# A change to a kernel

A Trainium2 kernel in raw Bass. Each change is traced through the code before it is run; then its result is given, and at the end why.

## The inputs

From the reference program:

~~~python
kernel_name = 'mk_seq_preln_d2_jaxref_r4_3c6320'
~~~

The reference program's inputs, by name, type and shape:

~~~text
L0_attn_x: float32 [16, 512, 256]
L0_attn_Wq: float32 [256, 256]
L0_attn_bq: float32 [256]
L0_attn_Wk: float32 [256, 256]
L0_attn_Wv: float32 [256, 256]
L0_attn_bv: float32 [256]
L0_attn_Wo: float32 [256, 256]
L0_attn_bo: float32 [256]
L0_ffn_w1_w: float32 [1024, 256]
L0_ffn_w1_s: float32 [1024]
L0_ffn_w2_w: float32 [1024, 256]
L0_ffn_w2_s: float32 [1024]
L0_ffn_h1_w: float32 [1024, 1024]
L0_ffn_h1_s: float32 [1024]
L0_ffn_h2_w: float32 [1024, 1024]
L0_ffn_h2_s: float32 [1024]
L0_ffn_w3_w: float32 [256, 1024]
L0_ffn_w3_s: float32 [256]
L1_attn_w_q: float32 [256, 256]
L1_attn_b_q: float32 [256]
L1_attn_w_k: float32 [256, 256]
L1_attn_b_k: float32 [256]
L1_attn_w_v: float32 [256, 256]
L1_attn_b_v: float32 [256]
L1_attn_w_out: float32 [256, 256]
L1_attn_b_out: float32 [256]
L1_ffn_weight: float32 [256, 256]
L1_ffn_aux_weight1: float32 [256, 256]
L1_ffn_aux_weight2: float32 [256, 256]
L1_ffn_bias: float32 [256]
~~~

## The kernel

This version passes the check below. Parts that the changes do not touch are left out, as marked.

~~~python
from collections import namedtuple
from contextlib import ExitStack
import numpy as np
import concourse.bass as bass
from concourse import mybir
F32 = mybir.dt.float32
F32R = mybir.dt.float32r
U16 = mybir.dt.uint16
I32 = mybir.dt.int32
ALU = mybir.AluOpType
ACT = mybir.ActivationFunctionType
AX = mybir.AxisListType
P = 128
D = 256
KD = D // P
HID = 1024
KH = HID // P
S = 512
NB = S // P
T = 16
HEAD = 16
HT = S // 2
HB = HT // P
PAIRS = KH // 2
SLOTS = 4
WHOLES = 2
# ... lines 27 to 43 stand in the diff
    "CST": STATS,
    "CNO": {"xn_ready": NB},
    "CQ": {"key_bias": 2},
    "CB": {"bias_added": 1},
    "DST": STATS,
# ... lines 49 to 59 left out
    "CP": {"att_fill": 1, "prob_hi_ready": 1},
    "CO": {"att_fill": 1, "inverse": 1},
    "CF": {"att_fill": 2, "tanh_done": 2, "out_ready": 1},
    "LT": {"att_fill": 2, "xt_hi_ready": 2},
# ... lines 64 to 70 stand in the diff
    "WIDE": {},
    "FA": {"att_fill": 1},
    "TA0": {},
    "TA1": {"fold_hi": 1},
    "TA2": {"fold_hi": 1},
# ... lines 76 to 80 left out
RING_OF = {"": "att_fill", "a": "att_fill", "p": "att_fill", "m": "att_fill", "n": "att_fill", "c": "att_fill", "d": "ffn_fill", "f": "ffn_fill"}
NOT_SEMAPHORES = {"ffn_fill", "att_fill", "a_tile"}
LATE = "ln_stats ln_pow xn_ready key_bias bias_added xt_hi_ready v_hi_ready z_hi_ready row_max exp_bias prob_hi_ready inverse tanh_done out_ready".split()
def own_name(name, who):
# ... lines 85 to 91 stand in the diff
    for word in plan.split():
        who, _, name = word.rpartition(":")
        kind = name.rstrip("0123456789")
        digits = name[len(kind):]
        steps.append((kind, int(digits) if digits else 0, who))
# ... lines 97 to 103 stand in the diff
    return [s for s in PLAN if s[2] in whose]
CHECKED = ["w12", "h1", "h2", "w3"]
def total(steps):
    out = {}
# ... lines 108 to 113 left out
class Counts:
    def __init__(self, start, rate=None, it=None):
        self.now, self.rate, self.it = dict(start), rate or {}, it
        self.seen = {}
    def value(self, name, k=0):
        v = self.now.get(name, 0) + k
        r = self.rate.get(name, 0)
        return v if self.it is None or not r else self.it * r + v
    def bank(self, ring, k):
        v = self.now.get(ring, 0) + k
        n, r = v // RING + 1, self.rate.get(ring, 0) // RING
        return v % RING, (n if self.it is None or not r else self.it * r + n)
    def ago(self, ring, kind, j, late=False):
        return self.seen[kind, j, late].get(ring, 0) - self.now.get(ring, 0)
# ... lines 128 to 133 left out
        other.seen = dict(self.seen)
        return other
STAGE_OF = {"AST": "A", "BST": "B", "CST": "C", "DST": "C", "ES": "E"}
def stage_of(step):
    return "E" if step[2] == "d" else STAGE_OF[step[0]]
def before(value):
# ... lines 140 to 146 stand in the diff
BODY = PLAN
END = steps_from("""
# ... lines 149 to 155 stand in the diff
    "FIRST": None,
    "BODY": None,
    "END": None,
}
# ... lines 160 to 174 left out
def build(nc, a):
    with ExitStack() as ctx:
# ... lines 177 to 186 left out
        w3 = sb("w3", [P, KH, D], F32R)
# ... lines 188 to 196 left out
        wf = hi_lo("wf", [P, KD, D])
# ... lines 198 to 202 left out
        bv_row, bo_row, s3_row, bout_row, fb_row, u_row = (rows[:, r, :] for r in range(6))
        ident = sb("ident", [P, P])
        ones = sb("ones", [P, P])
        head_mask = sb("head_mask", [P, P])
        x = sb("x", [P, SLOTS, NB, D])
        xn_b = sb("xn_b", [P, HB, D])
        half_hi = sb("half_hi", [P, KD, HT], F32R)
        half_lo = sb("half_lo", [P, KD, HT], F32R)
        act0_hi = sb("act0_hi", [P, KH, HT], F32R)
        squares_at = -(-nc.sbuf_base // 32) * 32
        act_hi = [act0_hi, sb("act1_hi", [P, KH, HT], F32R)]
# ... lines 214 to 216 left out
        whole = sb("whole", [P, WHOLES, 2, HT])
        w_tmp = xn_b
        xn = sb("xn", [P, NB, D])
        silu_q = xn[:].rearrange("p (k b) d -> p k (b d)", k=KD)
        xt = hi_lo("xt", [P, KD, S])
        qz_hi = sb("qz_hi", [P, KD, S], F32R)
# ... lines 223 to 228 stand in the diff
        staged_at = -(-nc.sbuf_base // 32) * 32
        staged = sb("staged", [P, 4, KD, D])
        values = [nc.alloc_sbuf_tensor_at("values_hi", [P, NB, D], F32R, offset=staged_at), m_parts[:].rearrange("p h k d -> p (h k) d")]
        prob_t = [nc.alloc_sbuf_tensor_at(f"prob_t_{part}", [P, NB, P], F32R, offset=staged_at + 4 * P * NB * n)
# ... lines 233 to 250 left out
        def late(name, shape, at, dt=F32R):
# ... lines 252 to 259 left out
        late_end = late("end", [P, NB, D], 9 * NB * D, F32)
        late_end_t = [late(f"end_t_{part}", [P, KD, S], (10 + n) * NB * D) for n, part in enumerate(("hi", "lo"))]
# ... lines 262 to 270 left out
        w_bounced = [[sem(f"{n}_bounced{half}") for half in range(2)] for n in CHECKED]
        w_loaded = [[sem(f"{n}_loaded{half}") for half in range(2)] for n in CHECKED]
# ... lines 273 to 286 left out
        def steps_of(part, steps, counts, slots, order):
            at = {}
# ... lines 289 to 291 left out
            for step, piece in order or [(step, "") for step in steps]:
                here = at[step][0] if piece == "a" else at[step].pop(0)
# ... lines 294 to 318 left out
        def wait(eng, which, value):
            if value is not None and not (isinstance(value, int) and value <= 0):
                eng.wait_ge(which, value)
# ... lines 322 to 328 left out
        def to_fill(eng, c, ring, k):
            b, n = c.bank(ring, k)
            wait(eng, taken[ring][b], before(n))
            return banks[ring][b], full[ring][b]
        def filled(eng, c, ring, k):
            b, n = c.bank(ring, k)
            eng.wait_ge(full[ring][b], n)
            return banks[ring][b], taken[ring][b]
        def wait_taken(eng, c, ring, k):
            b, n = c.bank(ring, k)
# ... lines 339 to 344 stand in the diff
            halves = checked[j // 10].bitcast(U16).rearrange("p (n h) -> p n h", h=2)[:, :, 0]
            piece = halves[:, j % 10 * LOOK:(j % 10 + 1) * LOOK]
            return piece[:, :SQUARED], piece[:, SQUARED:]
        row2 = lambda row: row[:, None, :].broadcast_to([P, 2, D])
# ... lines 349 to 354 left out
        def _(sp):
            sp.dma_start(x[:, 0], x_in[0]).then_inc(x_loaded[0], 16)
            sp.dma_start(raw_wkv[:, :, 0:D], km("wk0T")).then_inc(a_loaded, 16)
            sp.dma_start(raw_wkv[:, :, D:2 * D], km("wv0T")).then_inc(a_loaded, 16)
            sp.dma_start(raw_wq, km("wq0T")).then_inc(q_loaded, 16)
            sp.dma_start(rows[:, 0:5, :], a["rows"][None].broadcast_to([P, 5, D])).then_inc(small_loaded, 16)
# ... lines 361 to 367 left out
            def part_of(name, half):
                rows_of = a[name].shape[0]
                return slice(0, rows_of) if half is None else slice(half * rows_of // 2, (half + 1) * rows_of // 2)
            def bounce(layer, name, half=None):
                piece = part_of(name, half)
                sp.dma_start(a["scratch_" + name][piece], a[name][piece]).then_inc(w_bounced[layer][half or 0], 16)
            def land(layer, name, tile, half=None, sem_of=None):
                source = a["scratch_" + name][part_of(name, half)].rearrange("(k p) n -> p k n", p=P)
                sp.dma_start(tile.bitcast(F32), source).then_inc(w_loaded[layer][half or sem_of or 0], 16)
# ... lines 377 to 392 stand in the diff
            bounce(3, "w3T")
            sp.wait_ge(w_bounced[2][1], 16)
            land(2, "h2T", h2[:, KH // 2:], 1)
# ... lines 396 to 405 left out
            for t in range(T - SLOTS):
                sp.wait_ge(s["out_ready"], t + 1)
# ... lines 408 to 410 left out
            for t in range(T - SLOTS, T):
                if t == T - 1:
                    for b in range(NB):
                        sp.wait_ge(s["late_out_ready"], b + 1)
                        sp.dma_start(x_out[t][:, b], x[:, t % SLOTS, b]).then_inc(x_stored, 16)
                else:
                    sp.wait_ge(s["out_ready"], t + 1)
                    sp.dma_start(x_out[t], x[:, t % SLOTS]).then_inc(x_stored, 16)
            sp.wait_ge(x_stored, 16 * (T - 1 + NB))
        @block.gpsimd
        def _(pool):
            pool.memset(ident[:], 0.0).then_inc(consts, 1)
            pool.memset(head_mask[:], 1.0).then_inc(consts, 1)
            pool.memset(ones[:], 1.0).then_inc(consts, 1)
# ... lines 425 to 434 left out
            def add_bias(c, own, xs, bias_row):
                pool.wait_ge(small_loaded, 16 * 3)
                wait_apart(pool, s[own.own + "xn_ready"], c.value(own.own + "xn_ready"))
# ... lines 438 to 444 left out
            def part(step, c, slots):
                kind, j, who = step
                own = own_of[who]
                if kind == "ES":
# ... lines 449 to 458 stand in the diff
                    add_bias(c, own, x[:, slots[who]], bo_row if kind == "AB" else bout_row)
                elif kind == "U":
                    n = c.now.get("ffn_ready", 0)
                    pool.wait_ge(s["hi_ready"], c.value("hi_ready", 1))
                    blocks = slice(2 * j, 2 * j + 2)
                    pool.tensor_tensor(act_lo[0][:, blocks], whole[:, n % WHOLES], act_hi[0][:, blocks].bitcast(F32),
                                       ALU.subtract).then_inc(s["ffn_ready"], 1)
                elif kind == "CF":
                    for g in range(2):
                        wait_apart(pool, s[own.own + "tanh_done"], c.value(own.own + "tanh_done", g + 1))
                        xs = x[:, slots[who], 2 * g:2 * g + 2, :]
                        last = pool.tensor_tensor(xs, xs, own.kv_b[:, 2 * g:2 * g + 2, :], ALU.add)
                    last.then_inc(s[own.own + "out_ready"], 1)
            walk(part, POOL_ORDERS)
        @block.vector
        def _(dve):
# ... lines 475 to 488 left out
            def normalise(c, own, xs, out, stage, nb):
                dve.wait_ge(s[own.own + "ln_pow"], c.value(own.own + "ln_pow"))
                for b in range(nb):
                    dve.tensor_scalar(out[:, b, :], xs[:, b, :], mv_of[stage][:, b, 0:1],
                                      rstd_of[stage][:, b:b + 1], ALU.subtract, ALU.mult).then_inc(s[own.own + "xn_ready"], 1)
            def part(step, c, slots, share=""):
                kind, j, who = step
                own = own_of[who]
                if kind == "AST":
                    n = c.value("a_tile")
                    dve.wait_ge(x_loaded[n % SLOTS], 16 * (n // SLOTS + 1))
                    statistics(c, own, x[:, slots[who]], "A", NB, share)
                elif kind == "CST":
# ... lines 502 to 507 stand in the diff
                    dve.wait_ge(s[own.own + "xn_ready"], c.value(own.own + "xn_ready"))
                    for b in range(NB):
                        last = dve.tensor_tensor_reduce(own.kv_b[:, b, :], own.xn[:, b, :], u_row, 1.0, 0.0,
                                                        ALU.mult, ALU.add, own.cq[:, 0, b:b + 1])
# ... lines 512 to 519 left out
                elif kind == "ES":
                    b, n = c.bank(own.ring, c.ago(own.ring, "CO", j, True))
                    dve.wait_ge(taken[own.ring][b], n)
                    dve.bn_stats(st[:, j, :], x[:, slots[who], j, :]).then_inc(s["late_ln_stats"], 1)
# ... lines 524 to 528 left out
                elif kind == "EN":
                    dve.wait_ge(s["late_ln_pow"], c.value("late_ln_pow"))
                    dve.tensor_scalar(own.xn[:, j, :], x[:, slots[who], j, :], mv_of["E"][:, j, 0:1],
                                      rstd_of["E"][:, j:j + 1], ALU.subtract, ALU.mult).then_inc(s["late_xn_ready"], 1)
                elif kind == "ET":
                    bank, out = filled(dve, c, own.ring, 0)
                    dve.wait_ge(s["late_xt_hi_ready"], c.value("late_xt_hi_ready", 1))
# ... lines 536 to 543 stand in the diff
                        b, n = c.bank("att_fill", c.ago("att_fill", "AO", 0) + 1)
                        wait_apart(dve, taken["att_fill"][b], n)
                    statistics(c, own, xs[:, HB * j:HB * j + HB], "B", HB)
# ... lines 547 to 557 stand in the diff
                                c.value(own.own + "xn_ready", c.ago(own.own + "xn_ready", norm, 0, who == "d") + NB))
                    wait(dve, s["xt_lo_ready"], c.value("xt_lo_ready"))
                    for there in range(P // 2 if share == "b" else 0, P // 2 if share == "a" else P, SQ):
                        for here in range(0, P, SQ):
                            into = turned[there:there + SQ].rearrange("p k (b n) -> p b k n", b=NB)
# ... lines 563 to 567 left out
                elif kind == "TL":
                    for k in range(KD):
                        dve.wait_ge(s["xt_hi_ready"], c.value("xt_hi_ready", c.ago("xt_hi_ready", "T", 0) + k + 1))
                        dve.tensor_tensor(own.xt[1][:, k, :], turned[:, k, :], own.xt[0][:, k, :].bitcast(F32),
                                          ALU.subtract).then_inc(s["xt_lo_ready"], 1)
                elif kind == "BT":
# ... lines 574 to 579 stand in the diff
                    bank, out = filled(dve, c, "ffn_fill", 1)
                    wait(dve, s["ffn_ready"], c.value("ffn_ready", 1 - WHOLES))
                    for o in range(2):
                        last = dve.scalar_tensor_tensor(whole[:, n % WHOLES, o, :], two(bank)[:, o, :],
                                                        scales[:, 1, 2 * j + o:2 * j + o + 1],
                                                        gated[:, j % 2, o, :], ALU.mult, ALU.mult)
                    last.then_inc(out, 1)
                    wait_taken(dve, c, "ffn_fill", 1)
# ... lines 588 to 601 stand in the diff
                elif kind == "AKV":
                    if j == 0 and c.it is None:
                        dve.wait_ge(small_loaded, 16 * 3)
                    if j == 0:
                        wait(dve, s[own.own + "out_ready"], c.value(own.own + "out_ready"))
                    dve.wait_ge(s["k_silu"], c.value("k_silu", 1))
                    bank, out = filled(dve, c, "att_fill", 0)
                    dve.tensor_tensor(kv_b[:, j, :], bank[:, D:2 * D], bv_row, ALU.add).then_inc(out, 1)
                    dve.tensor_scalar(xn[:, j, :], xn[:, j, :], 1.0, None, ALU.add).then_inc(s["phik_ready"], 1)
                elif kind == "AQ":
                    for k in range(KD):
# ... lines 613 to 616 left out
                        dve.scalar_tensor_tensor(qz[1][:, k, :], silu_q[:, k, :], 1.0, qz[0][:, k, :].bitcast(F32),
                                                 ALU.add, ALU.subtract).then_inc(s["phiq_ready"], 1)
                elif kind == "SCALE":
                    dve.tensor_scalar(scaled_bq[:], cols[:, 0, :], HEAD ** -0.25, None, ALU.mult).then_inc(wide, 1)
                elif kind == "AS":
# ... lines 622 to 624 left out
                    dve.tensor_tensor(kv[:], four(bank)[:, 0:2, :], head_mask[:, None, :].broadcast_to([P, 2, P]),
                                      ALU.mult).then_inc(out, 1)
                elif kind == "AM":
                    bank, out = filled(dve, c, "att_fill", 0)
                    dve.wait_ge(s["m_hi_ready"], c.value("m_hi_ready", 1))
                    dve.tensor_tensor(m_sb[1], two(bank), m_sb[0].bitcast(F32), ALU.subtract).then_inc(out, 1)
                elif kind == "CZ":
                    for k in range(KD):
                        bank, out = filled(dve, c, own.ring, k)
                        dve.wait_ge(s[own.own + "z_hi_ready"], c.value(own.own + "z_hi_ready", k + 1))
                        dve.scalar_tensor_tensor(own.qz[1][:, k, :], bank[:], z_bias[:, k:k + 1],
                                                 own.qz[0][:, k, :].bitcast(F32), ALU.add, ALU.subtract).then_inc(out, 1)
                elif kind == "AO":
                    dve.wait_ge(s[own.own + "bias_added"], c.value(own.own + "bias_added"))
                    for g in range(2):
                        bank, out = filled(dve, c, "att_fill", g)
                        xs = x[:, slots[who], 2 * g:2 * g + 2, :]
                        dve.tensor_tensor(xs, two(bank), xs, ALU.add).then_inc(out, 1)
                elif kind == "CV":
                    for g in range(2):
                        bank, out = filled(dve, c, own.ring, g)
                        dve.wait_ge(s[own.own + "v_hi_ready"], c.value(own.own + "v_hi_ready", g + 1))
                        blocks = slice(2 * g, 2 * g + 2)
                        dve.tensor_tensor(own.values[1][:, blocks, :], two(bank), own.values[0][:, blocks, :].bitcast(F32),
                                          ALU.subtract).then_inc(out, 1)
# ... lines 650 to 654 left out
                elif kind == "CS":
                    bank, _ = filled(dve, c, own.ring, 0)
# ... lines 657 to 659 left out
                    dve.scalar_tensor_tensor(own.sm[:, 1, q], own.sm[:, 0, q], own.cq[:, 1, q], own.cq[:, 1, q],
                                             ALU.add, ALU.subtract).then_inc(s[own.own + "row_max"], 1)
# ... lines 662 to 664 left out
                elif kind == "CO":
# ... lines 666 to 671 left out
                    dve.scalar_tensor_tensor(xs, bank[:, 0:D], own.sm[:, 4, q], xs, ALU.mult, ALU.add).then_inc(out, 1)
                elif kind == "CF":
                    for g in range(2):
                        bank, out = filled(dve, c, own.ring, g)
                        dve.tensor_tensor(own.kv_b[:, 2 * g:2 * g + 2, :], two(bank), row2(fb_row), ALU.add).then_inc(out, 1)
# ... lines 677 to 687 left out
                elif kind in ("TA", "TAKE"):
                    def take_split(ring, k, dst, nth):
                        bank, out = filled(dve, c, ring, k)
                        dve.tensor_copy(dst[0][:], two(bank)).then_inc(s["fold_hi"], 1)
                        dve.wait_ge(s["fold_hi"], nth)
                        dve.tensor_tensor(dst[1][:], two(bank), dst[0][:].bitcast(F32), ALU.subtract).then_inc(out, 1)
                    if kind == "TA":
                        made = c.ago("ffn_fill", "FA", j)
                        if j == 0:
                            bank, out = filled(dve, c, "ffn_fill", made)
                            dve.tensor_copy(t1, two(bank)).then_inc(out, 1)
                        else:
                            take_split("ffn_fill", made, wz if j == 1 else wvo, j)
                    else:
# ... lines 702 to 706 left out
                        dve.tensor_tensor(bout_row, two(bank)[:, 0, :], bout_row, ALU.add).then_inc(out, 1)
# ... lines 708 to 712 left out
                elif kind == "CHECK":
                    bank, out = filled(dve, c, "att_fill", 0)
                    dve.tensor_reduce(flag[:, j:j + 1], bank[:, 0:2 * LOOKS[j]], AX.X, ALU.add).then_inc(out, 1)
                    if j == len(CHECKED) - 1:
                        wait_taken(dve, c, "att_fill", 0)
                        dve.tensor_reduce(flag[:, 4:5], flag[:, 0:4], AX.X, ALU.add).then_inc(all_checked, 1)
            walk(part, DVE_ORDERS)
        @block.scalar
        def _(act):
            def part(step, c, slots):
# ... lines 723 to 731 stand in the diff
                        act.activation(own.xt[0][:, k, :], turned[:, k, :], ACT.Copy)\
                           .then_inc(s[own.own + "xt_hi_ready"], 1)
# ... lines 734 to 739 stand in the diff
                    bank, out = filled(act, c, "ffn_fill", 0)
                    for o in range(2):
                        last = act.activation(gated[:, j % 2, o, :], two(bank)[:, o, :], ACT.Silu,
                                              scale=scales[:, 0, 2 * j + o:2 * j + o + 1])
                    last.then_inc(out, 1)
                elif kind in ("G", "H"):
                    n = c.now.get("ffn_ready", 0)
                    act.wait_ge(s["ffn_ready"], c.value("ffn_ready", 1 - WHOLES))
                    bank, out = filled(act, c, "ffn_fill", 0)
                    layer = 2 if kind == "G" else 3
                    for o in range(2):
# ... lines 751 to 756 stand in the diff
                       .then_inc(s["k_silu"], 1)
                elif kind == "AQ":
                    act.wait_ge(wide, 1)
                    for k in range(KD):
# ... lines 761 to 763 left out
                elif kind == "CV":
                    for g in range(2):
                        bank, _ = filled(act, c, own.ring, g)
                        act.activation(own.values[0][:, 2 * g:2 * g + 2, :], two(bank), ACT.Copy)\
                           .then_inc(s[own.own + "v_hi_ready"], 1)
                elif kind == "AM":
                    bank, _ = filled(act, c, "att_fill", 0)
                    act.activation(m_sb[0], two(bank), ACT.Copy).then_inc(s["m_hi_ready"], 1)
                elif kind == "CZ":
                    for k in range(KD):
                        bank, _ = filled(act, c, own.ring, k)
# ... lines 775 to 782 left out
                elif kind == "CP":
                    bank, _ = filled(act, c, own.ring, 0)
                    act.activation(own.prob_t[0][:], four(bank), ACT.Copy).then_inc(s[own.own + "prob_hi_ready"], 1)
                elif kind == "CF":
                    for g in range(2):
                        wait_taken(act, c, own.ring, g)
                        act.activation(own.kv_b[:, 2 * g:2 * g + 2, :], own.kv_b[:, 2 * g:2 * g + 2, :], ACT.Tanh)\
                           .then_inc(s[own.own + "tanh_done"], 1)
                elif kind == "ET":
                    bank, _ = filled(act, c, own.ring, 0)
# ... lines 793 to 800 stand in the diff
                    act.activation(early_squares[:] if j < 20 else late_squares[:, :SQUARED], low_halves(j)[0], ACT.Square,
                                   accum_out=lowsum[:, j // 10, 2 * (j % 10) + 1:2 * (j % 10) + 2])\
                       .then_inc(s["look_sum"], 1)
                elif kind == "PREP":
                    act.wait_ge(q_loaded if j else a_loaded, 16 * 2)
                    act.activation((wq if j else wkv)[0][:], raw_wq if j else raw_wkv, ACT.Copy).then_inc(s["split_hi"], 1)
            walk(part, ACT_ORDERS)
        @block.tensor
        def _(pe):
# ... lines 810 to 815 left out
            def pairs3(lhsT, rhs):
                return [(lhsT[0], rhs[0]), (lhsT[0], rhs[1]), (lhsT[1], rhs[0])]
            def product3(out, blocks):
                return product(out, [pair for lhsT, rhs in blocks for pair in pairs3(lhsT, rhs)])
            def of(parts, *index):
                return [part[(slice(None), *index)] for part in parts]
            def ffn_products(c, layer, emit):
# ... lines 823 to 825 left out
                if layer not in flags:
                    wait_taken(pe, c, "att_fill", c.ago("att_fill", "CHECK", layer))
                    flags[layer] = pe.value_load(flag[0:1, layer:layer + 1].bitcast(I32))
                with pe.If(flags[layer] == 0):
# ... lines 830 to 849 stand in the diff
                def emit(view):
                    for k in halves(piece, KH):
                        if j == 0 and k % 2 == 0:
                            pe.wait_ge(s["ffn_ready"], c.value("ffn_ready", k // 2 + 1 - PAIRS))
# ... lines 854 to 861 left out
                ffn_products(c, layer, emit)
            def part(step, c, slots, piece=""):
                kind, j, who = step
# ... lines 865 to 877 stand in the diff
                        pe.wait_ge(s[own.own + "xn_ready"], c.value(own.own + "xn_ready", c.ago(own.own + "xn_ready", "BNO", j) + b + 1))
                        for k in range(KD):
                            last = pe.transpose(two(bank)[:, k, b * P:(b + 1) * P],
                                                xn_b[:, b, k * P:(k + 1) * P], ident[:])
# ... lines 882 to 888 stand in the diff
                            for o in range(2):
                                cols_o = slice((2 * j + o) * P, (2 * j + o + 1) * P)
                                last = product(two(bank)[:, o, :],
                                               [(view(w12[:, which, k, cols_o]), view(moving[:, k, :]))
                                                for k in range(KD) for moving in (half_hi, half_lo)])
                            last.then_inc(done, 1)
                    ffn_products(c, 0, emit)
                elif kind == "G":
                    hidden(c, 1, h1, 0, j, piece)
# ... lines 898 to 919 stand in the diff
                    tok = slice(j * P, (j + 1) * P)
# ... lines 921 to 926 stand in the diff
                        bank, done = to_fill(pe, c, "att_fill", o)
                        out_o = slice(o * P, (o + 1) * P)
                        product3(bank[:], [(of(wq, k, out_o), of(xt, k, slice(None))) for k in range(KD)])\
# ... lines 930 to 938 left out
                elif kind == "AM":
                    wait_taken(pe, c, "att_fill", c.ago("att_fill", "AS", 0))
# ... lines 941 to 944 left out
                elif kind == "AO":
                    wait_taken(pe, c, "att_fill", c.ago("att_fill", "AM", 0))
                    pe.wait_ge(s["phiq_ready"], c.value("phiq_ready"))
                    for g in halves(piece, 2):
                        bank, done = to_fill(pe, c, "att_fill", g)
                        for b in range(2):
                            tok = slice((2 * g + b) * P, (2 * g + b + 1) * P)
                            last = product3(two(bank)[:, b, :],
# ... lines 953 to 960 stand in the diff
                            last = product3(two(bank)[:, b, :],
# ... lines 962 to 967 stand in the diff
                        product3(bank[:], [(of(wz, k, out_o), of(own.xt, k, slice(None))) for k in range(KD)])\
                            .then_inc(done, 1)
                elif kind == "CS":
                    if j == 0:
                        for k in range(KD):
                            wait_taken(pe, c, own.ring, c.ago(own.ring, "CZ", 0, who == "d") + k)
                    bank, done = to_fill(pe, c, own.ring, 0)
                    tok = slice(j * P, (j + 1) * P)
                    product3(bank[:], [(of(own.qz, k, tok), of(own.xt, k, slice(None))) for k in range(KD)])\
                        .then_inc(done, 1)
                elif kind == "CP":
                    wait_taken(pe, c, own.ring, c.ago(own.ring, "CS", j, who == "d"))
# ... lines 980 to 983 left out
                elif kind == "CO":
                    if j == 0:
                        for g in range(2):
                            wait_taken(pe, c, own.ring, c.ago(own.ring, "CV", 0, who == "d") + g)
                    wait_taken(pe, c, own.ring, c.ago(own.ring, "CP", j, who == "d"))
                    bank, done = to_fill(pe, c, own.ring, 0)
                    everything = slice(None)
# ... lines 991 to 998 stand in the diff
                            last = product3(two(bank)[:, b, :],
                                            [(of(own.xt, k, tok), of(wf, k, slice(None))) for k in range(KD)])
                        last.then_inc(done, 1)
                elif kind == "ET":
                    bank, done = to_fill(pe, c, own.ring, 0)
                    pe.wait_ge(s["late_xn_ready"], c.value("late_xn_ready", c.ago("late_xn_ready", "EN", j, True) + 1))
                    for k in range(KD):
# ... lines 1006 to 1016 stand in the diff
                    bank, done = to_fill(pe, c, "ffn_fill", 0)
                    for o in range(KD):
                        last = product(two(bank)[:, o, :],
                                       [(left[:, k, o * P:(o + 1) * P], right[:, k, :]) for k in range(KD)])
                    last.then_inc(done, 1)
                elif kind == "FOLD":
# ... lines 1023 to 1033 left out
                    wait_taken(pe, c, "ffn_fill", c.ago("ffn_fill", "FA", 0))
# ... lines 1035 to 1041 left out
                elif kind == "CHECK":
# ... lines 1043 to 1045 left out
                    product(bank[:, 0:2 * LOOKS[j]], [(ones[:], lowsum[:, j, 0:2 * LOOKS[j]])]).then_inc(done, 1)
# ... lines 1047 to 1086 left out
~~~

## The check

Each version is built for the chip and then run in the instruction-level simulator with its race detector on. The run must end, and the outputs must be finite and agree with the reference within bounds. A version can fail by a data race, a semaphore race, a deadlock, NaN or inf, wrong values, a read of memory that it has not written, or a refusal by the build. The simulator fills memory that was never written with NaN and refuses most reads of bytes that still belong to an earlier tile.

## Change 1, to the kernel above

~~~diff
--- before.py
+++ after.py
@@ -27,17 +27,20 @@
 RING = 4
 EPS = 1e-5
 LOOK = 2048
-SQUARED = 768
+SQUARED = 1024
 SQ = 32
 STATS = {"ln_stats": 3, "ln_pow": 1}
 ADDS = {
     "U": {"ffn_fill": 2, "hi_ready": 1, "ffn_ready": 1},
     "G": {"ffn_fill": 1, "hi_ready": 1, "ffn_ready": 1},
     "H": {"ffn_fill": 1, "hi_ready": 1, "ffn_ready": 1},
-    "W": {"ffn_fill": 1, "b_done": 1},
+    "W0": {"ffn_fill": 2, "b_done": 1},
+    "W1": {"ffn_fill": 1, "b_done": 1},
     "BST": STATS,
     "BNO": {"xn_ready": HB},
     "BT": {"ffn_fill": 1, "bt_hi": 1},
+    "NT": {"b_turned": 1, "bt_hi": 1},
+    "NTL": {"bt_lo": 1},
     "AST": {**STATS, "a_tile": 1},
     "ANO": {"xn_ready": NB},
     "AB": {"bias_added": 1},
@@ -64,7 +67,7 @@
     "ES": {**STATS},
     "EN": {"xn_ready": 1},
     "ET": {"att_fill": 1, "xt_hi_ready": 1},
-    "EF": {"att_fill": 1, "tanh_done": 1, "out_ready": 1},
+    "EF": {"att_fill": 1, "out_ready": 1},
     "WARM": {},
     "SCALE": {},
     "PREP": {"split_hi": 1, "split_lo": 1},
@@ -85,7 +88,7 @@
     return "late_" + name if who == "d" and name in LATE else name
 def added(step):
     kind, number, who = step
-    adds = ADDS[f"{kind}{number}" if kind == "TA" else kind]
+    adds = ADDS[f"{kind}{number}" if kind in ("TA", "W") else kind]
     return {RING_OF[who] if name == "att_fill" else own_name(name, who): n for name, n in adds.items()}
 def steps_from(plan):
     steps = []
@@ -97,7 +100,7 @@
     return steps
 PLAN = steps_from("""
     U0 c:CST U1 U2 U3 c:CNO G0 c:LT c:CB c:CQ G1 c:CV c:CZ G2 c:CS0 G3 c:CP0 c:CS1 c:CS2 c:CO0 c:CP1 c:CS3
-    H0 c:CO1 c:CP2 H1 c:CO2 BST1 c:CP3 BNO1 a:AST H2 c:CO3 c:DST H3 BT1 c:DNO W0 c:LT a:ANO U0 U1 c:CF a:T a:TL
+    H0 c:CO1 c:CP2 H1 c:CO2 BST1 c:CP3 BNO1 a:AST H2 c:CO3 c:DST H3 NT1 NTL1 c:DNO W0 c:LT a:ANO U0 U1 c:CF a:T a:TL
     U2 U3 a:AB a:AKV0 a:AKV1 a:AKV2 G0 a:AKV3 G1 G2 a:AS a:AQ a:AM G3 a:AO H0 H1 n:BST0 n:BNO0 H2 H3 n:BT0
     W1""")
 def only(*whose):
@@ -140,7 +143,7 @@
     return None if isinstance(value, int) and value <= 1 else value - 1
 FIRST = steps_from("""
     WARM24 p:AST p:ANO p:AB PREP0 p:LT p:AKV0 SCALE p:AKV1 p:AKV2 p:AKV3 PREP1 p:AS f:FA0 p:AQ a:AST f:FA1 p:AM f:FA2
-    f:TA0 p:AO a:ANO a:LT LOOK00 LOOK01 f:TA1 m:BST0 a:AKV0 a:AKV1 f:TA2 m:BNO0 WARM4 m:BT0 CHECK0
+    f:TA0 p:AO a:ANO a:LT LOOK00 LOOK01 f:TA1 m:BST0 a:AKV0 a:AKV1 f:TA2 m:BNO0 m:BT0 CHECK0
     U0 U1 U2 U3 LOOK10 a:AB LOOK11 a:AKV2 LOOK12 a:AKV3 LOOK13 CHECK1 a:AS a:AQ
     G0 a:AM G1 a:AO WIDE G2 LOOK20 LOOK21 FOLD0 TAKE0 G3 LOOK22 LOOK23 CHECK2 LOOK30
     H0 CHECK3 H1 BST1 BNO1 H2 H3 BT1 W0 U0 U1 U2 U3 G0 G1 G2 G3 H0 H1 n:BST0 n:BNO0 H2 H3 n:BT0 W1""")
@@ -149,7 +152,7 @@
     U0 U1 U2 U3 G0 G1 G2 G3 H0 H1 BST1 BNO1 H2 H3 BT1 W0 U0 U1 U2 U3 G0 G1 G2 G3 H0 H1 c:CST c:CNO H2 c:LT H3 c:CB W1
     d:CST c:CQ c:CV c:CZ d:CNO d:LT c:CS0 c:CS1 d:CB d:CQ d:CV c:CP0 c:CO0 d:CZ c:CP1 c:CO1 c:CS2 c:CS3
     d:CS0 d:CS1 c:CP2 c:CO2 c:CP3 c:CO3 d:CP0 d:CO0 c:DST d:CS2 d:CP1 d:ES0 d:CO1 d:EN0 c:DNO d:CS3 d:ET0 c:LT d:ES1 d:EN1
-    d:CP2 d:EF0 c:CF d:CO2 d:ET1 d:EF1 d:ES2 d:CP3 d:EN2 d:CO3 d:ET2 d:EF2 d:ES3 d:EN3 d:ET3 d:EF3""")
+    d:CP2 d:EF0 c:CF d:CO2 d:ET1 d:EF1 d:ES2 d:CP3 d:EN2 d:CO3 d:ES3 d:ET2 d:EF2 d:EN3 d:ET3 d:EF3""")
 def order_from(plan):
     return [(steps_from(word.rstrip("ab"))[0], word[len(word.rstrip("ab")):]) for word in plan.split()]
 PE_ORDERS = {
@@ -223,6 +226,7 @@
         turned_at = -(-nc.sbuf_base // 32) * 32
         qz = [qz_hi, sb("qz_lo", [P, KD, S], F32R)]
         turned = nc.alloc_sbuf_tensor_at("turned", [P, KD, S], F32, offset=turned_at)
+        turned_b = nc.alloc_sbuf_tensor_at("turned_b", [P, KD, HT], F32, offset=turned_at)
         kv_b = sb("kv_b", [P, NB, D])
         m_parts = sb("m_parts", [P, 2, KD, D], F32R)
         m_sb = [m_parts[:, 0], m_parts[:, 1]]
@@ -339,6 +343,8 @@
             eng.wait_ge(taken[ring][b], n)
         two = lambda bank: bank[:].rearrange("p (a n) -> p a n", a=2)
         four = lambda bank: bank[:].rearrange("p (a n) -> p a n", a=4)
+        by_block = lambda bank: bank[:].rearrange("p (b k n) -> p b k n", b=2, k=KD)
+        tokens_of = lambda xt, g: xt.rearrange("p k (g b n) -> p g b k n", g=2, b=2)[:, g]
         def landed(j):
             return w_loaded[j // 10][j % 10 * 2 // LOOKS[j // 10]]
         def low_halves(j):
@@ -377,16 +383,16 @@
             bounce(0, "w1T")
             bounce(0, "w2T")
             sp.dma_start(x[:, 1], x_in[1]).then_inc(x_loaded[1], 16)
+            bounce(1, "h1T", 0)
             sp.wait_ge(w_bounced[0][0], 16 * 2)
             land(0, "w1T", w12[:, 0])
             land(0, "w2T", w12[:, 1], None, 1)
-            bounce(1, "h1T", 0)
             bounce(1, "h1T", 1)
             sp.wait_ge(w_bounced[1][0], 16)
             land(1, "h1T", h1[:, :KH // 2], 0)
-            bounce(2, "h2T", 0)
             sp.wait_ge(w_bounced[1][1], 16)
             land(1, "h1T", h1[:, KH // 2:], 1)
+            bounce(2, "h2T", 0)
             bounce(2, "h2T", 1)
             sp.wait_ge(w_bounced[2][0], 16)
             land(2, "h2T", h2[:, :KH // 2], 0)
@@ -449,10 +455,6 @@
                     pool.wait_ge(s["late_ln_stats"], c.value("late_ln_stats", 3))
                     pool.tensor_tensor(rstd_of["E"][:, j:j + 1], var_eps_of["E"][:, j:j + 1], minus_half[:, 0:1], ALU.pow)\
                         .then_inc(s["late_ln_pow"], 1)
-                elif kind == "EF":
-                    pool.wait_ge(s["late_tanh_done"], c.value("late_tanh_done", 1))
-                    xb = x[:, slots[who], j, :]
-                    pool.tensor_tensor(xb, xb, late_end[:, j, :], ALU.add).then_inc(s["late_out_ready"], 1)
                 elif kind in STAGE_OF:
                     inverse_deviation(c, own, stage_of(step), HB if kind == "BST" else NB)
                 elif kind in ("AB", "CB"):
@@ -502,6 +504,8 @@
                     wait_apart(dve, s["b_done"], c.value("b_done"))
                     statistics(c, own, x[:, slots[who]], stage_of(step), NB, share)
                 elif kind in ("ANO", "CNO", "DNO"):
+                    if kind == "ANO":
+                        wait(dve, s["phiq_ready"], c.value("phiq_ready"))
                     wait(dve, s["turned"], c.value("turned"))
                     normalise(c, own, x[:, slots[who]], own.xn, "A" if kind == "ANO" else "E" if who == "d" else "C", NB)
                 elif kind == "CQ":
@@ -536,8 +540,9 @@
                     dve.tensor_tensor(late_end_t[1][:, :, j * P:(j + 1) * P], four(bank)[:, 0:KD, :],
                                       late_end_t[0][:, :, j * P:(j + 1) * P].bitcast(F32), ALU.subtract).then_inc(out, 1)
                 elif kind == "EF":
-                    bank, out = filled(dve, c, own.ring, 0)
-                    dve.tensor_tensor(late_end[:, j, :], bank[:, 0:D], fb_row, ALU.add).then_inc(out, 1)
+                    wait_taken(dve, c, own.ring, 0)
+                    xb = x[:, slots[who], j, :]
+                    dve.tensor_tensor(xb, xb, late_end[:, j, :], ALU.add).then_inc(s["late_out_ready"], 1)
                 elif kind == "BST":
                     xs = x[:, slots[who]]
                     if j == 0:
@@ -547,11 +552,11 @@
                 elif kind == "BNO":
                     normalise(c, own, x[:, slots[who], HB * j:HB * j + HB], xn_b, "B", HB)
                 elif kind == "LT":
-                    for k in range(KD):
-                        bank, out = filled(dve, c, own.ring, k)
-                        dve.wait_ge(s[own.own + "xt_hi_ready"], c.value(own.own + "xt_hi_ready", k + 1))
-                        dve.tensor_tensor(own.xt[1][:, k, :], bank[:], own.xt[0][:, k, :].bitcast(F32), ALU.subtract)\
-                           .then_inc(out, 1)
+                    for g in range(2):
+                        bank, out = filled(dve, c, own.ring, g)
+                        dve.wait_ge(s[own.own + "xt_hi_ready"], c.value(own.own + "xt_hi_ready", g + 1))
+                        dve.tensor_tensor(tokens_of(own.xt[1], g), by_block(bank), tokens_of(own.xt[0], g).bitcast(F32),
+                                          ALU.subtract).then_inc(out, 1)
                 elif kind == "T":
                     norm = "ANO" if who in "ap" else "DNO" if ("DNO", 0, who == "d") in c.seen else "CNO"
                     dve.wait_ge(s[own.own + "xn_ready"],
@@ -574,6 +579,20 @@
                     bank, out = filled(dve, c, "ffn_fill", 0)
                     dve.wait_ge(s["bt_hi"], c.value("bt_hi", 1))
                     dve.tensor_tensor(half_lo[:], two(bank), half_hi[:].bitcast(F32), ALU.subtract).then_inc(out, 1)
+                elif kind == "NT":
+                    dve.wait_ge(s["xn_ready"], c.value("xn_ready", c.ago("xn_ready", "BNO", j) + HB))
+                    wait(dve, s["bt_lo"], c.value("bt_lo"))
+                    for there in range(P // 2 if share == "b" else 0, P // 2 if share == "a" else P, SQ):
+                        for here in range(0, P, SQ):
+                            into = turned_b[there:there + SQ].rearrange("p k (b n) -> p b k n", b=HB)
+                            last = dve.transpose(into[:, :, :, here:here + SQ],
+                                                 xn_b[here:here + SQ].rearrange("p b (k n) -> p b k n", k=KD)
+                                                 [:, :, :, there:there + SQ])
+                    if share != "a":
+                        last.then_inc(s["b_turned"], 1)
+                elif kind == "NTL":
+                    dve.wait_ge(s["bt_hi"], c.value("bt_hi"))
+                    dve.tensor_tensor(half_lo[:], turned_b[:], half_hi[:].bitcast(F32), ALU.subtract).then_inc(s["bt_lo"], 1)
                 elif kind == "U":
                     n = c.now.get("ffn_ready", 0)
                     wait_taken(dve, c, "ffn_fill", 0)
@@ -588,14 +607,18 @@
                     dve.tensor_copy(act_hi[0][:, 2 * j:2 * j + 2], whole[:, n % WHOLES]).then_inc(s["hi_ready"], 1)
                 elif kind in ("G", "H"):
                     n, dst, blocks = c.now.get("ffn_ready", 0), 1 if kind == "G" else 0, slice(2 * j, 2 * j + 2)
-                    wait_taken(dve, c, "ffn_fill", 0)
-                    dve.tensor_copy(act_hi[dst][:, blocks], whole[:, n % WHOLES]).then_inc(s["hi_ready"], 1)
                     dve.wait_ge(s["hi_ready"], c.value("hi_ready", 1))
                     dve.tensor_tensor(act_lo[dst][:, blocks], whole[:, n % WHOLES], act_hi[dst][:, blocks].bitcast(F32),
                                       ALU.subtract).then_inc(s["ffn_ready"], 1)
                 elif kind == "W":
-                    bank, out = filled(dve, c, "ffn_fill", 0)
-                    dve.tensor_tensor(w_tmp[:], two(bank), row2(s3_row), ALU.mult).then_inc(out, 1)
+                    if j == 0:
+                        for b in range(HB):
+                            bank, out = filled(dve, c, "ffn_fill", b)
+                            dve.tensor_tensor(w_tmp[:, b, :], bank[:, 0:D], s3_row, ALU.mult).then_inc(out, 1)
+                        wait_taken(dve, c, "ffn_fill", 1)
+                    else:
+                        bank, out = filled(dve, c, "ffn_fill", 0)
+                        dve.tensor_tensor(w_tmp[:], two(bank), row2(s3_row), ALU.mult).then_inc(out, 1)
                     wait_taken(dve, c, "ffn_fill", 0)
                     xs = x[:, slots[who], HB * j:HB * j + HB, :]
                     dve.tensor_tensor(xs, xs, w_tmp[:], ALU.add).then_inc(s["b_done"], 1)
@@ -723,9 +746,9 @@
                 kind, j, who = step
                 own = own_of[who]
                 if kind == "LT":
-                    for k in range(KD):
-                        bank, _ = filled(act, c, own.ring, k)
-                        act.activation(own.xt[0][:, k, :], bank[:], ACT.Copy).then_inc(s[own.own + "xt_hi_ready"], 1)
+                    for g in range(2):
+                        bank, _ = filled(act, c, own.ring, g)
+                        act.activation(tokens_of(own.xt[0], g), by_block(bank), ACT.Copy).then_inc(s[own.own + "xt_hi_ready"], 1)
                 elif kind == "T":
                     act.wait_ge(s["turned"], c.value("turned", 1))
                     for k in range(KD):
@@ -734,6 +757,10 @@
                 elif kind == "BT":
                     bank, _ = filled(act, c, "ffn_fill", 0)
                     act.activation(half_hi[:], two(bank), ACT.Copy).then_inc(s["bt_hi"], 1)
+                elif kind == "NT":
+                    act.wait_ge(s["b_turned"], c.value("b_turned", 1))
+                    filled(act, c, "ffn_fill", c.ago("ffn_fill", "U", 3) + 1)
+                    act.activation(half_hi[:], turned_b[:], ACT.Copy).then_inc(s["bt_hi"], 1)
                 elif kind == "U":
                     if j >= 2:
                         wait_taken(act, c, "ffn_fill", -3)
@@ -751,6 +778,9 @@
                         last = act.activation(whole[:, n % WHOLES, o, :], two(bank)[:, o, :], ACT.Gelu,
                                               scale=scales[:, layer, 2 * j + o:2 * j + o + 1])
                     last.then_inc(out, 1)
+                    wait_taken(act, c, "ffn_fill", 0)
+                    act.activation(act_hi[1 if kind == "G" else 0][:, 2 * j:2 * j + 2], whole[:, n % WHOLES], ACT.Copy)\
+                       .then_inc(s["hi_ready"], 1)
                 elif kind == "AKV":
                     bank, _ = filled(act, c, "att_fill", 0)
                     act.activation(xn[:, j, :], bank[:, 0:D], ACT.Silu, scale=HEAD ** -0.25)\
@@ -793,8 +823,8 @@
                     act.activation(late_end_t[0][:, :, j * P:(j + 1) * P], four(bank)[:, 0:KD, :], ACT.Copy)\
                        .then_inc(s["late_xt_hi_ready"], 1)
                 elif kind == "EF":
-                    wait_taken(act, c, own.ring, 0)
-                    act.activation(late_end[:, j, :], late_end[:, j, :], ACT.Tanh).then_inc(s["late_tanh_done"], 1)
+                    bank, out = filled(act, c, own.ring, 0)
+                    act.activation(late_end[:, j, :], bank[:, 0:D], ACT.Tanh).then_inc(out, 1)
                 elif kind == "LOOK":
                     act.wait_ge(landed(j), 16)
                     wait(act, s["look_sum"], c.value("look_sum"))
@@ -830,20 +860,30 @@
                     emit(lambda ap: ap)
                 with pe.Else():
                     emit(lambda ap: ap.bitcast(F32))
-            def wait_turned(c, own, who):
+            def wait_turned(c, own, who, sides=range(2)):
                 turns = [c.seen[kind, 0, False].get("xt_hi_ready", 0) if (kind, 0, False) in c.seen else -1
                          for kind in ("T", "LT")]
                 if turns[0] > turns[1] and who != "d":
                     pe.wait_ge(s["xt_lo_ready"], c.value("xt_lo_ready"))
                     return
-                for k in range(KD):
-                    wait_taken(pe, c, own.ring, c.ago(own.ring, "LT", 0, who == "d") + k)
+                for g in sides:
+                    wait_taken(pe, c, own.ring, c.ago(own.ring, "LT", 0, who == "d") + g)
+            def wait_half(c):
+                turns = {(at.get("bt_hi", 0), kind, j) for (kind, j, _), at in c.seen.items() if kind in ("BT", "NT")}
+                if not turns:
+                    wait_taken(pe, c, "ffn_fill", -2)
+                    return
+                _, kind, j = max(turns)
+                if kind == "BT":
+                    wait_taken(pe, c, "ffn_fill", c.ago("ffn_fill", "BT", j))
+                else:
+                    pe.wait_ge(s["bt_lo"], c.value("bt_lo"))
             def halves(piece, n):
                 return range(n // 2 if piece == "b" else 0, n // 2 if piece == "a" else n)
-            def begun(c, ring, piece):
+            def begun(c, ring, piece, k=0):
                 if piece != "b":
-                    return to_fill(pe, c, ring, 0)
-                b, _ = c.bank(ring, 0)
+                    return to_fill(pe, c, ring, k)
+                b, _ = c.bank(ring, k)
                 return banks[ring][b], full[ring][b]
             def hidden(c, layer, weights, src, j, piece):
                 bank, done = begun(c, "ffn_fill", piece)
@@ -865,13 +905,14 @@
                 own = own_of[who]
                 if kind == "LT":
                     norm = "ANO" if who in "ap" else "DNO" if ("DNO", 0, who == "d") in c.seen else "CNO"
-                    pair = [to_fill(pe, c, own.ring, k) for k in range(KD)]
+                    pair = [to_fill(pe, c, own.ring, g) for g in range(2)]
                     for b in range(NB):
                         pe.wait_ge(s[own.own + "xn_ready"], c.value(own.own + "xn_ready", c.ago(own.own + "xn_ready", norm, 0, who == "d") + b + 1))
-                        for k, (bank, done) in enumerate(pair):
-                            last = pe.transpose(four(bank)[:, b, :], own.xn[:, b, k * P:(k + 1) * P], ident[:])
-                            if b == NB - 1:
-                                last.then_inc(done, 1)
+                        bank, done = pair[b // 2]
+                        for k in range(KD):
+                            last = pe.transpose(by_block(bank)[:, b % 2, k, :], own.xn[:, b, k * P:(k + 1) * P], ident[:])
+                        if b % 2:
+                            last.then_inc(done, 1)
                 elif kind == "BT":
                     bank, done = to_fill(pe, c, "ffn_fill", 0)
                     for b in range(HB):
@@ -882,7 +923,7 @@
                     last.then_inc(done, 1)
                 elif kind == "U":
                     if j == 0 and piece != "b":
-                        wait_taken(pe, c, "ffn_fill", -1 if c.it is None and c.now["ffn_fill"] == 4 else -2)
+                        wait_half(c)
                     def emit(view):
                         for which in halves(piece, 2):
                             bank, done = to_fill(pe, c, "ffn_fill", which)
@@ -898,22 +939,25 @@
                 elif kind == "H":
                     hidden(c, 2, h2, 1, j, piece)
                 elif kind == "W":
-                    bank, done = begun(c, "ffn_fill", piece)
+                    banks_of = [begun(c, "ffn_fill", piece, b) for b in range(HB if j == 0 else 1)]
                     def emit(view):
                         for k in halves(piece, KH):
                             if k % 2 == 0:
                                 pe.wait_ge(s["ffn_ready"], c.value("ffn_ready", k // 2 + 1 - PAIRS))
                             for b in range(HB):
+                                bank, done = banks_of[b if j == 0 else 0]
+                                into = bank[:, 0:D] if j == 0 else two(bank)[:, b, :]
                                 for half, part_of in enumerate((act_hi[0], act_lo[0])):
-                                    last = pe.matmul(two(bank)[:, b, :], view(part_of[:, k, b * P:(b + 1) * P]),
-                                                     view(w3[:, k, :]), start=k == 0 and b == 0 and half == 0,
+                                    last = pe.matmul(into, view(part_of[:, k, b * P:(b + 1) * P]),
+                                                     view(w3[:, k, :]), start=k == 0 and (b == 0 or j == 0) and half == 0,
                                                      stop=k == KH - 1 and half == 1, skip_group_check=True)
-                        if piece != "a":
-                            last.then_inc(done, 1)
+                                if k == KH - 1 and (b == HB - 1 or j == 0):
+                                    last.then_inc(done, 1)
                     ffn_products(c, 3, emit)
                 elif kind == "AKV":
+                    if j % 2 == 0:
+                        wait_turned(c, own, who, [j // 2])
                     if j == 0:
-                        wait_turned(c, own, who)
                         if c.it is None:
                             pe.wait_ge(s["split_lo"], 1)
                     bank, done = to_fill(pe, c, "att_fill", 0)
@@ -921,6 +965,7 @@
                     product3(bank[:], [(of(xt, k, tok), of(wkv, k, slice(None))) for k in range(KD)])\
                         .then_inc(done, 1)
                 elif kind == "AQ":
+                    wait_turned(c, own, who)
                     if c.it is None and piece != "b":
                         pe.wait_ge(s["split_lo"], 2)
                     for o in halves(piece, KD):
@@ -953,8 +998,8 @@
                                             [(of(qz, k, tok), of(m_sb, k, slice(None))) for k in range(KD)])
                         last.then_inc(done, 1)
                 elif kind == "CV":
-                    wait_turned(c, own, who)
                     for g in halves(piece, 2):
+                        wait_turned(c, own, who, [g])
                         bank, done = to_fill(pe, c, own.ring, g)
                         for b in range(2):
                             tok = slice((2 * g + b) * P, (2 * g + b + 1) * P)
@@ -962,6 +1007,7 @@
                                             [(of(own.xt, k, tok), of(wvo, k, slice(None))) for k in range(KD)])
                         last.then_inc(done, 1)
                 elif kind == "CZ":
+                    wait_turned(c, own, who)
                     for o in halves(piece, KD):
                         bank, done = to_fill(pe, c, own.ring, o)
                         out_o = slice(o * P, (o + 1) * P)
@@ -991,8 +1037,8 @@
                     product3(bank[:, 0:D], [(of(own.prob_t, b, everything), of(own.values, b, everything)) for b in range(NB)])\
                         .then_inc(done, 1)
                 elif kind == "CF":
-                    wait_turned(c, own, who)
                     for g in halves(piece, 2):
+                        wait_turned(c, own, who, [g])
                         bank, done = to_fill(pe, c, own.ring, g)
                         for b in range(2):
                             tok = slice((2 * g + b) * P, (2 * g + b + 1) * P)
@@ -1006,11 +1052,14 @@
                         last = pe.transpose(four(bank)[:, k, :], own.xn[:, j, k * P:(k + 1) * P], ident[:])
                     last.then_inc(done, 1)
                 elif kind == "EF":
+                    bank, done = to_fill(pe, c, own.ring, 0)
+                    pe.matmul(bank[:, 0:D], ones[0:1, :], fb_row[0:1], start=True, stop=False)
                     wait_taken(pe, c, own.ring, c.ago(own.ring, "ET", j, True))
-                    bank, done = to_fill(pe, c, own.ring, 0)
                     tok = slice(j * P, (j + 1) * P)
-                    product3(bank[:, 0:D], [(of(late_end_t, k, tok), of(wf, k, slice(None))) for k in range(KD)])\
-                        .then_inc(done, 1)
+                    pairs = [pair for k in range(KD) for pair in pairs3(of(late_end_t, k, tok), of(wf, k, slice(None)))]
+                    for n, (lhsT, rhs) in enumerate(pairs):
+                        last = pe.matmul(bank[:, 0:D], lhsT, rhs, start=False, stop=n == len(pairs) - 1)
+                    last.then_inc(done, 1)
                 elif kind == "FA":
                     pe.wait_ge(c_loaded, 16 * 7)
                     left, right = ((raw_a1, raw_f), (raw_q, raw_k), (raw_v, raw_out))[j]
~~~

### Trace

1. The hunks in order.
 - `SQUARED` 768→1024; ADDS splits W into W0 (two ffn fills) and W1, and adds NT (`b_turned`, `bt_hi`) and NTL (`bt_lo`). EF loses `tanh_done`; `added` keys W by number.
 - BODY: BT1 becomes NT1 NTL1. FIRST drops WARM4. END moves `d:ES3` before `d:ET2`.
 - `turned_b` is placed at `turned_at`, over `qz_lo`. `by_block` and `tokens_of` are new views.
 - : the places of the first h1 and the first h2 bounce among the waits and lands change.
 - EF: Pool arm gone; DVE adds, ACT applies tanh from PSUM, PE adds `fb_row`.
 - ANO waits on `phiq_ready`. LT splits by token half. NT and NTL get arms on DVE and ACT.
 - G/H: the high copy moves from DVE to ACT. W0 uses two banks.
 - PE: `wait_turned` takes sides; `wait_half`, `begun(k)`; AKV, AQ, CV, CZ, CF waits move.

2. Ring arithmetic. `bank` uses `rate // RING`, so BODY's ffn fills must be a multiple of 4. Before: U 16, G 8, H 8, W 2, BT 2 = 36. After: U 16, G 8, H 8, W0 2, W1 1, BT0 1 = 36, nine rounds per bank. The lost BT1 fill is replaced by W0's second.

3. W0 on PE. `banks_of` holds two banks, and `start=k == 0 and (b == 0 or j == 0) and half == 0` starts each bank once, at k=0. For k=7, b=0 and b=1 each increment their own `done`. Piece "a" stops at k=3 and increments nothing; piece "b" takes banks without a wait and increments. For j=1 the one bank starts at b=0 and is incremented at b=1. DVE reads `bank[:, 0:D]` of each, then waits on both takens before the add from `w_tmp`. Counts match `ffn_fill: 2`.

4. `wait_half`. FIRST, first U0: BT0 is the last fill, ago −1, the old special case. FIRST, second U0: BT1 then W0 gives −3, computed through `ago`. BODY, first U0: BT0 has the largest `bt_hi`; BT0 and W1 give −2, the same at FIRST's tail and BODY's tail. BODY, second U0: NT1 is latest, so PE waits `bt_lo` at it·1+1; NTL waited on `bt_hi`, so both halves are written. END gets BT0, then BT1. No stale choice appears.

5. NT's transpose. `into` is [32, 2, 2, 128] from `turned_b`, sliced to 32 columns. Result: `turned_b[there+i, k, b*128+here+j] = xn_b[here+j, b, k*128+there+i]`. For there=0, here=0 and there=96, here=96 this is the layout of `half_hi` [P, KD, HT]. All 16 blocks are covered over shares a and b, and `b_turned` rises only after the last.

6. Can NT overwrite `qz_lo` while PE still reads it? The last reader is c:CS3, early in the body; DVE's CS arm does `filled(dve, c, own.ring, 0)` for that product, before H1 in the plan. Can T overwrite `turned_b` too early? ACT's read is closed by NTL's `dve.wait_ge(s["bt_hi"], ...)`. NTL's own read precedes W0, whose `wait_taken` waits for later DVE products on a strict FIFO engine, before `a:T`.

7. Are `half_hi` and `half_lo` still read by U3? ACT does `filled(act, c, "ffn_fill", c.ago("ffn_fill", "U", 3) + 1)`. U3 has two fills, so +1 is its second. PE matmuls complete in program order, per the Trainium skill's TensorE page, so the earlier U reads are over. NTL follows through `bt_hi`. `xn_b` as `w_tmp`: NT's reads are closed by `b_turned` to ACT to `bt_hi` to NTL, before W0 writes it.

8. G/H on ACT. Gelu writes `whole`, increments `out`; ACT then waits for that very count before the copy, so its own read after write is closed. Reuse of `whole[n % 2]` waits `ffn_ready` at n−1, meaning the subtraction of n−2 is done. Writing `act_hi[1]` under the previous H: G's bank is full only after those H matmuls.

9. Does `hi_ready`, now raised by DVE in U and ACT in G/H, admit a race? ACT's first G0 increment needs PE's G0, which at k=6 waits `ffn_ready` with 4−PAIRS=0, all of U0 to U3, and each U's Pool waited on `hi_ready`. In the other direction, DVE's H3 waits for ACT's H3 increment before DVE reaches the next U0. Increments stay ordered.

10. `early_squares` starts at `squares_at`, where `act1_hi` lies, and ACT now writes there in FIRST's G0. PE's G0 passes `wait_taken(... "CHECK", layer)`, which follows the lowsum of all layer-1 looks. Ordered. The squares' allocation lines are left out; the width 1024+1024 equals the same LOOK of 2048.

11. LT. PE writes blocks b=0,1 into bank g=0 as (b, k, n) and b=2,3 into g=1; `tokens_of` gives [p, b, k, n] with steps 128, 512, 1, three free dims, the same shape as `by_block`. That fits the three 3-D patterns of tensor_tensor. DVE reads each bank after ACT's `xt_hi_ready`, so the two do not meet in a bank. Totals stay two fills and two increments.

12. Consumers. AKV0 waits side 0 and AKV2 side 1; tokens 0–1 and 2–3 match. CV and CF take blocks 2g, 2g+1 and wait side g. AQ and CZ use all tokens and wait both. CS follows CZ on PE. After `a:T`, `wait_turned` takes the `xt_lo_ready` branch.

13. ANO's new wait is the count of AQ so far: zero, hence skipped, for p:ANO; later AQs are earlier in DVE order, so no cycle.

14. EF. `ones[0:1, :]` by `fb_row[0:1]`, [1,128] and [1,256] in F32, puts the bias on every row; it starts the group, and six float32r products follow with start=False. `ones` already serves CHECK on PE, and `fb_row` is row 4 of the DMA of rows 0:5, waited on by DVE long before END. ACT reads the bank in PSUM, legal, and raises taken; DVE waits for it before adding. `late_out_ready` rises in order 0–3, as SP expects. DVE's order ES3, ET2, EF2, EN3 has no backward dependence: ES3 needs only CO3.

15. DMA. Each bounce half has its own semaphore; `w_bounced[0][0]` still expects 32 from w1T and w2T. Every land follows its wait.

16. Open points. The other engines' order tables are left out, so whether one names BT1 cannot be seen. `tokens_of` calls `rearrange` on `xt` directly, with `hi_lo` left out. Neither gives a printed fault.

17. Forecast: no printed line yields a race, a miscount or an illegal operand. The riskiest access is NT's write of `turned_b` over `qz_lo` and its handover to `half_hi`; DVE's CS `filled`, ACT's `filled` on U3 and NTL's `bt_hi` wait close it. The version is expected to pass, with the unseen order tables as the main doubt.

Verdict before the run: it passes the check (chance of passing: 75 in 100).

### Result

The version passed the check.

## Why change 1 passed

A near version failed with a data race:

~~~text
RaceCondition: Single-core race (core 0)
READ(half_hi) without proper synchronization with prior op WRITE(half_hi) which is Activation instruction #98, but this READ is only synchronized with Activation instructions through #97.
Prior Instruction I-6578 : ACT Activation wait:S[ffn_fill_full3]>=10 out=[dt.float32r@half_hi_set:[[512, 128], [1, 512]]] in=[dt.float32@ffn_fill_3_set:[[512, 128], [1, 512]], 0, 1, 0] func=ActivationFunctionType.Copy  update:S[bt_hi]++1
[cut]
~~~

From that version to this one:

~~~diff
--- before.py
+++ after.py
@@ -871,5 +871,8 @@
             def wait_half(c):
                 turns = {(at.get("bt_hi", 0), kind, j) for (kind, j, _), at in c.seen.items() if kind in ("BT", "NT")}
-                _, kind, j = max(turns, default=(0, "NT", 0))
+                if not turns:
+                    wait_taken(pe, c, "ffn_fill", -2)
+                    return
+                _, kind, j = max(turns)
                 if kind == "BT":
                     wait_taken(pe, c, "ffn_fill", c.ago("ffn_fill", "BT", j))
~~~

The place where the near version broke is PE's wait before a `U0` reads `half_hi` and `half_lo`. `Counts.__init__` sets `self.seen = {}`, so a part can begin with no `BT` or `NT` on record. `wait_half` then takes `if not turns:` and runs `wait_taken(pe, c, "ffn_fill", -2)`. FIRST and BODY, the parts that another part follows, both end `n:BT0 W1`; W1 adds one fill, so -2 is BT0's fill. Its taken count comes from DVE's `half_lo` subtraction, which waited on `bt_hi`; both halves are then written.

The near version instead used `default=(0, "NT", 0)`, so PE waited on `bt_lo`, which only NTL raises. That says nothing about BT0. The two versions differ only when `turns` is empty.

The message names ACT's `half_hi` copy with `S[ffn_fill_full3]>=10`: bank 3, round 10, fill index 39. Counting FIRST (3 FA, m:BT0, then U, G, H, BT1, W0 as 2, U, G, H) puts n:BT0 at 39, if FOLD and TAKE add no ffn fill; their entries are left out. The reader is not named; after that write the next PE step to read `half_hi` is BODY's first `U0`.

The rule comes from the code and the message: a reader on another engine must wait on a semaphore its own writer's chain raises.

On a chip. No chip run of this version is shown, and a pass in the simulator leaves that open.

The trace in hindsight. The forecast was right. Step 4 took up the wait that mattered, though step 17 named a different access as the riskiest, and it reached the right count, -2, but by a path the code does not take. Its words "BODY, first U0: BT0 has the largest `bt_hi`" are false: there `turns` is empty, since otherwise the near version would behave identically, and the `not turns` branch supplies -2. Step 4 never examined that branch, the only change that separates pass from race. Its conclusion "No stale choice appears" still holds.

Steps 10 and 16 leaned on left-out lines and said so; step 13's claim about "DVE order" also rests on a table not printed. The pass settles, for the simulator, step 16's doubts over the order tables and `hi_lo`.

To carry over. When a wait is chosen from a history of earlier steps, check the case of an empty history at the start of a loop body, and that the fallback waits on the semaphore which the actual last writer raises.
